# A change to a kernel

A Trainium2 kernel in raw Bass for eight cores. Each change is traced through the code before it is run; then its result is given, and at the end why.

## The inputs

The reference program's inputs, by name, type and shape, before any split over the cores:

~~~text
L0_attn_hidden_states: float32 [1, 2048, 128]
L0_attn_Wq: float32 [128, 128]
L0_attn_bq: float32 [128]
L0_attn_Wk: float32 [128, 128]
L0_attn_bk: float32 [128]
L0_attn_Wv: float32 [128, 128]
L0_attn_bv: float32 [128]
L0_attn_Wo: float32 [128, 128]
L0_attn_bo: float32 [128]
L0_attn_rel_W: float32 [3, 256]
L0_attn_rel_b: float32 [3]
L0_attn_logical_bias: float32 [16, 3]
L0_attn_gate_W: float32 [16, 128]
L0_attn_gate_b: float32 [16]
L0_ffn_Wr1: float32 [128, 64]
L0_ffn_br1: float32 [64]
L0_ffn_ln_scale: float32 [64]
L0_ffn_ln_bias: float32 [64]
L0_ffn_Wr2: float32 [64, 8]
L0_ffn_br2: float32 [8]
L0_ffn_W1: float32 [8, 128, 1024]
L0_ffn_b1: float32 [8, 1024]
L0_ffn_W2: float32 [8, 512, 128]
L0_ffn_b2: float32 [8, 128]
~~~

## The kernel

This version passes the check below. Parts that the changes do not touch are left out, as marked.

~~~python
from contextlib import ExitStack
from dataclasses import dataclass
import concourse.bass as bass
from concourse import mybir
F32 = mybir.dt.float32
F16 = mybir.dt.float16
I32 = mybir.dt.int32
ALU = mybir.AluOpType
ACT = mybir.ActivationFunctionType
AX_X = mybir.AxisListType.X
P = 128
NCORES = 8
S, D = 2048, 128
H, HD = 16, 8
T = S // P
OWN = S // NCORES
QT = OWN // P
NS = 512
FC = S // NS
CT = NS // P
GROUPS, SIDES, GH = 4, 2, 2
SIDE = P // SIDES
# ... lines 23 to 26 left out
UQ = P // GH
UNITS = OWN // UQ
STEPS = UNITS * T
PAIRS = GROUPS * FC
MAXS = SIDES * PAIRS
HPS = H // SIDES
IB = 8
WHOLE_ROWS, ROWS = 4 * IB, 6 * IB
BLOCKS = P // IB // SIDES
HALVES = 2
CW = S // HALVES
JC = CW // P
# ... lines 39 to 42 left out
E, F = 8, 512
FT = F // P
# ... lines 45 to 62 left out
def build(nc, x, consts, w1, w2, out):
    a_dram = nc.dram_tensor("a_parts", [2, OWN, 4, H], F16, kind="Internal").ap()
    p_dram = nc.dram_tensor("p_parts", [QT * HALVES, P, 4, CW], F16, kind="Internal").ap()
# ... lines 66 to 137 left out
def layer(nc, sb, sem, g):
# ... lines 139 to 141 left out
    p_dram, a_dram, w1, w2, out = g["p_dram"], g["a_dram"], g["w1"], g["w2"], g["out"]
    with ExitStack() as ctx:
# ... lines 144 to 167 left out
        gtop = sb("gtop", [P, UNITS, HPS], F32, ctx)
        gparts = sb("gparts", [P, 2, QT, 2, 2, H], F16, ctx)
        ast = sb("ast", [P, QT * BLOCKS, H], F16, ctx)
        diag = sb("diag", [P, IB], F16, ctx)
        acur = sb("acur", [P, QT, BLOCKS * H, IB], F16, ctx)
        ex = sb("ex", [P, QT, 2, 2, NS], F32, ctx)
        prob = sb("prob", [P, QT, HALVES, 2, CW], F32, ctx)
        pp = sb("pp", [P, 2, 4, CW], F16, ctx)
        pst = sb("pst", [P, 2, BLOCKS, CW], F16, ctx)
        pst2 = ex[:, :, :, :, :].rearrange("p t a e n -> p (t a e n)").bitcast(F16).rearrange("p (b k) -> p b k", b=BLOCKS)
        stacks = {(0, 0): pst[:, 0], (0, 1): pst[:, 1], (1, 0): pst2, (1, 1): pst[:, 0]}
        kh = pst[:, 1, 0:2, :].rearrange("p a n -> p (a n)")
        kl = pst[:, 1, 2:4, :].rearrange("p a n -> p (a n)")
        mx = sb("mx", [P, MAXS], F32, ctx)
# ... lines 182 to 186 left out
        xn2 = sb("xn2", [P, QT, D], F32, ctx)
# ... lines 188 to 193 left out
        lgt = sb("lgt", [P, QT, E], F32, ctx)
        pairs = sb("pairs", [P, E, E], F32, ctx)
        same = sb("same", [P, E, E], F32, ctx)
        chosen = sb("chosen", [P, QT, E], F32, ctx)
        row = sb("row", [P, QT], F32, ctx)
        apart = sb("apart", [P, QT, E], F32, ctx)
        wts = sb("wts", [P, QT, E], F32, ctx)
        down_wts = sb("down_wts", [P, QT, E], F32, ctx)
        wtT = sb("wtT", [E, QT, P], F32, ctx)
        b1s = sb("b1s", [P, E, 2 * FT], F32, ctx)
        G = sb("G", [P, PACE, P], F32, ctx)
        hid = sb("hid", [P, 2, FT, P], F32, ctx)
        w1p = prob[:, :, :, :, :].rearrange("p t c r k -> p (t c r k)").bitcast(F16).rearrange(
            "p (e a n) -> p e a n", e=E, a=2)
        w2s = pst[:, 1].rearrange("p b k -> p (b k)").bitcast(F32).rearrange("p (e n d) -> p e n d", e=E, n=FT)
        w1raw = [xs[:, T - 2 * F // D:, :].rearrange("p t d -> p (t d)"), xT[:, S - 2 * F:]]
        names = ["first", "later", "bn", "rs", "xn", "xn_act", "tr", "xt", "kc", "kh", "kl", "units", "w_small", "w_q",
                 "w_nat", "w_rel", "q_ps", "qum", "qud", "qb", "nat_ps", "nat", "turn", "gexp", "w_top", "gate", "gparts", "zero_a", "a_out", "a_in",
# ... lines 212 to 218 stand in the diff
        for c in range(FC):
            s[f"x{c}"] = sem(f"a_x{c}", ctx)
        for half in range(HALVES):
            s[f"k_in{half}"] = sem(f"a_k_in{half}", ctx)
            for w in range(P // UQ):
                for v in range(SIDES):
                    s[f"st_in{half}{w}{v}"] = sem(f"a_st_in{half}{w}{v}", ctx)
                    if half:
                        s[f"st_late{half}{w}{v}"] = sem(f"a_st_late{half}{w}{v}", ctx)
        for w in range(P // UQ):
            s[f"p_out{w}"] = sem(f"a_p_out{w}", ctx)
        for t in range(QT):
            for name in ("ag", "rs", "h", "hrs", "hg", "r", "w"):
                s[f"{name}{t}"] = sem(f"e_{name}{t}", ctx)
# ... lines 233 to 238 stand in the diff
        OWN_QUERIES = (1, 2)
        NATURAL = 3
        BUSY_BANKS = (7, 3)
# ... lines 242 to 244 left out
        HIDDEN = QT * E * FT
# ... lines 246 to 248 left out
        def cols(c):
            return slice(c * NS, (c + 1) * NS)
        def unit(n):
            return divmod(n, P // UQ)
        def relation_sums(t, c):
            half, at = divmod(c, FC // HALVES)
            return prob[:, t, half, :, at * NS:(at + 1) * NS]
        def hidden(n):
            rest, ft = divmod(n, FT)
            t, e = divmod(rest, E)
            return t, e, ft, rest
        WHOLE = slice(0, CW)
        QUARTERS = (slice(0, NS), slice(NS, CW))
        def place(t, c, cols=None):
            return 2 * (0 if (t, c) == (0, 0) else 3 + c if t == 1 else 1 + QUARTERS.index(cols))
        max_banks = (psM[:, 0, :], psM[:, 1, :], psX[:, :])
        def half_of(t, c):
            return t * HALVES + c
        def parts_of(t, c):
            return pp[:, half_of(t, c) % 2].rearrange("p (r n) k -> p r n k", n=2)
        with nc.Block() as block:
            @block.sync
            def _(sp):
                xv = x_view(g["x"])
                for c in range(FC):
                    sp.dma_start(xs[:, CT * c:CT * (c + 1), :], xv[:, CT * c:CT * (c + 1), :]).then_inc(s[f"x{c}"], 16)
                sp.dma_start(cst[:, N_FIRST:], g["consts"][:, N_FIRST:]).then_inc(s["later"], 16)
                def stack_keys(half):
                    sp.wait_ge(s["kl"], 2 * (half + 1))
                    here = slice(half * CW, (half + 1) * CW)
                    for first, part in ((0, kh), (LOW_QUERIES, kh), (LOW_KEYS, kl)):
# ... lines 280 to 316 stand in the diff
                for z in range(2):
                    sp.dma_start(a_dram[z].rearrange("(t p) a h -> p t (a h)", p=P),
                                 gparts[:, z].rearrange("p t r n h -> p t (r n h)")).then_inc(s["a_out"], 16)
                stack_keys(1)
                sp.wait_ge(s["a_out"], 16 * 2)
                sp.wait_ge(s["zero_a"], 1)
                for z in range(2):
                    first, last = ((0, WHOLE_ROWS), (WHOLE_ROWS, ROWS))[z]
                    from_queries = a_dram[z][:, 0:4:1 + z].rearrange("(b v i) a h -> v (i a) b h", v=SIDES, i=IB)
                    for v in range(SIDES):
                        sp.dma_start(ast[v * SIDE + first:v * SIDE + last, :, :], from_queries[v]).then_inc(s["a_in"], 16)
                def load_w1(e):
                    if e == 0:
                        sp.wait_ge(s["xn"], FC * ON_DVE)
                        sp.wait_ge(s["xn_act"], FC * (CT - ON_DVE))
                    elif e == 1:
                        sp.wait_ge(s["kc"], FC)
                        sp.wait_ge(s["v_ps"], FC)
                        sp.wait_ge(s["b_ps"], 3 * FC)
# ... lines 336 to 356 stand in the diff
                sp.wait_ge(s["out"], 16 * QT)
            @block.gpsimd
            def _(pool):
# ... lines 360 to 390 left out
                def diagonal(n):
                    t, w = unit(n)
                    blocks = slice(n * UB, (n + 1) * UB)
                    rows = slice(w * UB * H, (w + 1) * UB * H)
                    nc.gpsimd.tensor_tensor(
                        acur[:, t, rows, :],
                        ast[:, blocks, :].rearrange("p b (h a) -> p (b h) a", a=1).to_broadcast([P, UB * H, IB]),
                        diag[:, :].rearrange("p (a i) -> p a i", a=1).to_broadcast([P, UB * H, IB]),
                        ALU.mult).then_inc(s["acur"], 1)
                def sums(t, c):
                    pool.wait_ge(s["ex"], EXPS * c + 4 * (t + 1))
                    a, added = relation_sums(t, c), s[("add_last", "add1")[t]]
                    nc.gpsimd.tensor_tensor(a, a, ex[:, t, c % 2, :, :], ALU.add).then_inc(added, 1)
                    if t == 1:
                        pool.wait_ge(added, c + 1)
                        nc.gpsimd.tensor_scalar(a, a, CAP, 0.0, ALU.min, ALU.max).then_inc(s["sum1"], 1)
                def lows(t, c, first=0, classes=2, cols=WHOLE):
                    end = first + classes
                    pool.wait_ge(s["hi"], place(t, c, cols) + end)
                    a = parts_of(t, c)
# ... lines 411 to 418 stand in the diff
                def queries(n):
                    full = [P, GROUPS, GH, UQ]
                    mine = qud[:, :, n * UQ:(n + 1) * UQ]
                    nc.gpsimd.tensor_tensor(qb[:, n], mine.rearrange("p g (a i) -> p g a i", a=1).to_broadcast(full),
                                            zm[:, :].rearrange("p (a z b) -> p a z b", a=1, b=1).to_broadcast(full),
                                            ALU.mult).then_inc(s["qb"], 1)
                pool.wait_ge(s["qud"], GROUPS)
                queries(0)
# ... lines 427 to 431 left out
                nc.gpsimd.tensor_tensor(gtop[:, :, :], gate2, dL[:, 2:3, H:].to_broadcast([P, UNITS, HPS]),
# ... lines 433 to 438 left out
                    twice = gated[:, t, :, :].rearrange("p r (a h) -> p r a h", a=1).to_broadcast([P, 2, 2, H])
                    pool.wait_ge(s["gparts"], t + 1)
                    nc.gpsimd.tensor_tensor(gparts[:, 1, t], twice, gparts[:, 0, t], ALU.subtract).then_inc(s["gparts"], 1)
# ... lines 442 to 462 stand in the diff
                b1 = C("b1").rearrange("p (e n) -> p e n", e=E)
                nc.gpsimd.tensor_copy(b1s[:, :, FT:], b1[:, :, FT:]).then_inc(s["b1_sc"], 1)
# ... lines 465 to 471 stand in the diff
                    pool.wait_ge(s["w_hi"], e + 1)
                    nc.gpsimd.tensor_tensor(w1p[:, e, 1, :], raw, w1p[:, e, 0, :], ALU.subtract).then_inc(s["w_lo"], 1)
# ... lines 474 to 485 stand in the diff
            @block.scalar
            def _(act):
                act.dma_start(cst[:, 0:N_FIRST], g["consts"][:, 0:N_FIRST]).then_inc(s["first"], 16)
                act.preload_act_table_set("natural_log_exp_and_others")
                def root(c):
                    rough_root(nc, act, s["rs"], g, slice(CT * c, CT * (c + 1)), ROOT_STEPS * c)
# ... lines 492 to 496 left out
                def tokens(c):
                    act.wait_ge(s["tr"], c + 1)
                    nc.scalar.copy(xT[:, cols(c)], banks[TRANSPOSED[c % 2]]).then_inc(s["xt"], 1)
                def high_keys(c):
                    act.wait_ge(s["kc"], c + 1)
                    nc.scalar.activation(kh[:, cols(c)], banks[KEYS[c]], ACT.Identity, bias=C("bkC")).then_inc(s["kh"], 1)
# ... lines 503 to 518 left out
                def logarithm(t, c, r, cols=WHOLE):
                    act.wait_ge(s[f"sum{t}"], c * FC // HALVES + cols.stop // NS)
                    a = prob[:, t, c, r, cols]
                    nc.scalar.activation(a, a, ACT.Ln, bias=1.0).then_inc(s["ln"], 1)
                def probability(t, c, r, cols=WHOLE):
                    act.wait_ge(s["ln"], place(t, c, cols) + r + 1)
                    a = prob[:, t, c, r, cols]
                    nc.scalar.activation(a, a, ACT.Exp, scale=-1.0).then_inc(s["prob"], 1)
                def highs(t, c, r, cols):
                    act.wait_ge(s["prob"], place(t, c, cols) + r + 1)
                    nc.scalar.copy(parts_of(t, c)[:, r, 0, cols], prob[:, t, c, r, cols]).then_inc(s["hi"], 1)
                def probabilities(t, c, cols=WHOLE):
                    for step in (logarithm, probability, highs):
                        for r in range(2):
                            step(t, c, r, cols)
# ... lines 534 to 564 left out
                probabilities(0, 0)
# ... lines 566 to 570 left out
                def top_columns(n):
# ... lines 572 to 574 left out
                    for z in range(GH):
                        half = slice(z * UQ, (z + 1) * UQ)
                        nc.scalar.activation(
                            shpad[half, :, :].rearrange("p g (v r) -> p g v r", v=SIDES)[:, :, :, SHIFT_ROW + GH + z],
                            gtop[half, n, :].rearrange("p (g v) -> p g v", v=SIDES), ACT.Copy,
                            scale=-1.0).then_inc(s["sh_top"], 1)
                def shift_rows(n):
                    act.wait_ge(s["sh_ps"], n + 1)
                    act.wait_ge(s["qb"], n + 1)
                    row = SIDE + SHIFT_ROW
                    nc.scalar.activation(qb[row:row + SHIFT_ROWS, n].rearrange("p g z i -> p (g z i)"),
                                         psX[row:row + SHIFT_ROWS, :], ACT.Copy,
                                         scale=1.0 / SHIFT_UNIT).then_inc(s["shrow"], 1)
                top_columns(0)
                relation_exps(3, 0)
# ... lines 590 to 596 stand in the diff
                        act.wait_ge(s["av"], k - 1)
                    nc.scalar.activation(ET[:, k % 2, :], psS[:, k % 2, :], ACT.Exp).then_inc(s["exps"], 1)
                def copy_outputs(n):
                    act.wait_ge(s["av"], T * (n + 1))
# ... lines 601 to 603 left out
                def copy_transposed(n):
# ... lines 605 to 608 left out
                    nc.scalar.copy(attT[:, :, w * UQ:(w + 1) * UQ],
                                   psX[0:VP * HD, 2 * P:3 * P].rearrange("p (z i) -> p z i", z=GH)).then_inc(s["aT"], 1)
                def copy_tokens(t):
                    act.wait_ge(s["xt2_ps"], t + 1)
                    nc.scalar.copy(xT2[:, t, :], banks[ROUTE[t]][:, 0:P]).then_inc(s["xt2"], 1)
                    act.wait_ge(s["xt2"], t + 1)
                    nc.scalar.copy(xp[:, 0, t, :], xT2[:, t, :]).then_inc(s["x_hi"], 1)
                def column_root(roots):
                    rough_root(nc, act, s[roots], g, slice(0, 1))
# ... lines 618 to 631 left out
                def gelu(n):
                    t, e, ft, _ = hidden(n)
                    act.wait_ge(s["x2ps"], n + 1)
                    if n == 0:
                        act.wait_ge(s["b1_sc"], 2)
                    if n >= PACE:
                        act.wait_ge(s["hd"], n - PACE + 1)
                    nc.scalar.activation(G[:, n % PACE, :], banks[X2_BANKS[n % PACE]][:, 0:P], ACT.Gelu_apprx_tanh,
# ... lines 640 to 647 stand in the diff
                               ROUTE_AT["router_statistics"] + 1: (column_root, "hrs0")})
                for k in range(STEPS):
                    n, j = divmod(k, T)
                    exps(k)
                    if n > 0 and j == 0:
# ... lines 653 to 665 stand in the diff
                          LAST_AT["router_gelu"]: router_gelu, LAST_AT["copy_hidden"]: copy_hidden,
                          LAST_AT["sigmoid"]: sigmoid}
                for n in range(HIDDEN):
                    gelu(n)
                    if n in beside:
                        beside[n](UNITS - 1 if n == LAST_AT["copy_transposed"] else QT - 1)
            @block.vector
            def _(dve):
                def statistics(c):
# ... lines 675 to 684 left out
                    return slice(CT * c, CT * (c + 1))
                def normalize(c):
                    tiles = slice(CT * c, CT * (c + 1))
# ... lines 688 to 693 left out
                def root(c):
                    newton_root(nc, dve, s["rs"], g, slice(CT * c, CT * (c + 1)), ROOT_STEPS * c)
                def low_keys(c):
                    dve.wait_ge(s["kh"], c + 1)
                    nc.vector.scalar_tensor_tensor(kl[:, cols(c)], banks[KEYS[c]], C("bkC"), kh[:, cols(c)], ALU.add,
# ... lines 699 to 701 left out
                for c in range(FC):
                    if c + 1 < FC:
# ... lines 704 to 708 left out
                    if c + 1 < FC:
# ... lines 710 to 735 left out
                def sums(c):
                    dve.wait_ge(s["ex"], EXPS * c + 4)
                    a = relation_sums(0, c)
                    nc.vector.tensor_tensor(a, a, ex[:, 0, c % 2, :, :], ALU.add).then_inc(s["add0"], 1)
                    dve.wait_ge(s["add0"], c + 1)
                    nc.vector.tensor_scalar(a, a, CAP, None, ALU.min).then_inc(s["sum0"], 1)
                def cap(c):
                    dve.wait_ge(s["add_last"], c - FC // HALVES + 1)
                    a = relation_sums(0, c)
                    nc.vector.tensor_scalar(a, a, CAP, None, ALU.min).then_inc(s["sum0"], 1)
                def maxima(lo, hi):
                    for m in range(lo, min(hi, MAXS)):
                        dve.wait_ge(s["mxs"], m + 1)
                        nc.vector.reduce_max(mx[:, m:m + 1], psM[:, m % 2, :], AX_X).then_inc(s["mxused"], 1)
# ... lines 750 to 754 left out
                def shift(n):
                    dve.wait_ge(s["mxused"], MAXS * (n + 1))
# ... lines 757 to 759 left out
                    for z in range(GH):
                        half = slice(z * UQ, (z + 1) * UQ)
# ... lines 762 to 771 left out
                def normalize(n):
# ... lines 773 to 778 left out
                    for z in range(GH):
                        half = slice(z * UQ, (z + 1) * UQ)
                        nc.vector.tensor_tensor(att[half, :, :].rearrange("p (a r) d -> p a r d", a=VP // VG),
                                                v[half, :, :, z * HD:(z + 1) * HD],
                                                den[half, :, :].rearrange("p a (r b) -> p a r b", b=1)
                                                .to_broadcast([UQ, VP // VG, VG, HD]), ALU.mult).then_inc(s["att"], 1)
# ... lines 785 to 803 left out
                def normalize_tokens(t):
                    dve.wait_ge(s[f"rs{t}"], ROOTED_STEPS[t])
                    nc.vector.tensor_scalar(xn2[:, t, :], xs[:, t, :], mv[:, t, 0:1], rstd[:, t:t + 1],
                                            ALU.subtract, ALU.mult).then_inc(s["xn2"], 1)
                def low_tokens(t):
                    dve.wait_ge(s["x_hi"], t + 1)
                    nc.vector.tensor_tensor(xp[:, 1, t, :], xT2[:, t, :], xp[:, 0, t, :], ALU.subtract).then_inc(s["x_lo"], 1)
                def router_statistics(t):
                    dve.wait_ge(s["h_ps"], t + 1)
# ... lines 813 to 817 left out
                    dve.wait_ge(s["xn2"], t + 1)
# ... lines 819 to 851 left out
                def rank(t):
# ... lines 853 to 856 left out
                    nc.vector.tensor_tensor(l, banks[ROUTE[t]][:, 3 * P:3 * P + E], C("br2"), ALU.add).then_inc(done, 1)
                    dve.wait_ge(done, 1)
                    mine = l.rearrange("p (e a) -> p e a", a=1).to_broadcast([P, E, E])
                    other = l.rearrange("p (a e) -> p a e", a=1).to_broadcast([P, E, E])
                    nc.vector.tensor_tensor(pairs[:, :, :], other, mine, ALU.is_gt).then_inc(done, 1)
                    nc.vector.tensor_tensor(same[:, :, :], other, mine, ALU.is_equal).then_inc(done, 1)
# ... lines 863 to 866 left out
                    nc.vector.tensor_tensor(flat(same), flat(same), C("before"), ALU.mult).then_inc(done, 1)
# ... lines 868 to 877 left out
                def compare(t):
# ... lines 879 to 882 left out
                    nc.vector.scalar_tensor_tensor(apart[:, t, :], l, 2.0, row[:, t:t + 1].to_broadcast([P, E]), ALU.mult,
# ... lines 884 to 897 left out
                def copy_weights(t):
                    dve.wait_ge(s["wT_ps"], t + 1)
                    nc.vector.tensor_copy(wtT[:, t, :], banks[ROUTE[t]][0:E, 0:P]).then_inc(s["wT"], 1)
# ... lines 901 to 905 left out
                def gated_hidden(n):
                    t, e, ft, to = hidden(n)
                    dve.wait_ge(s["x1ps"], n + 1)
                    dve.wait_ge(s["gl"], n + 1)
                    if ft == 0 and to >= 2:
                        dve.wait_ge(s["yps"], to - 1)
                    nc.vector.scalar_tensor_tensor(hid[:, to % 2, ft, :], banks[X1_BANKS[n % PACE]][:, 0:P],
                                                   b1s[:, e, ft:ft + 1], G[:, n % PACE, :], ALU.add,
                                                   ALU.mult).then_inc(s["hd"], 1)
                def gather(to):
                    t, e = divmod(to, E)
# ... lines 917 to 921 left out
                    else:
                        dve.wait_ge(s["acc"], to)
                    nc.vector.scalar_tensor_tensor(xs[:, t, :], banks[SUM_BANK][:, 0:P], down_wts[:, t, e:e + 1], xs[:, t, :],
# ... lines 925 to 932 stand in the diff
                maxima(CAP_AT[0], CAP_AT[1])
                cap(3)
                maxima(CAP_AT[1], MAXS)
                shift(0)
                shift_rows(0)
                dve.wait_ge(s["v"], FC)
                nc.vector.memset(psO[:, :], 0.0).then_inc(s["zero_o"], 1)
                for k in range(STEPS):
                    n, j = divmod(k, T)
                    if n + 1 < UNITS and j == SHIFT_AT:
# ... lines 943 to 945 left out
                    if n + 1 < UNITS and j == SHIFT_AT:
# ... lines 947 to 978 left out
                beside = {LAST_AT["residual"]: residual, LAST_AT["token_statistics"]: token_statistics,
# ... lines 980 to 985 left out
                for n in range(HIDDEN):
                    t, e, ft, to = hidden(n)
# ... lines 988 to 996 left out
            def _(pe):
# ... lines 998 to 1009 left out
                def keys(c):
                    pe.wait_ge(s["xt"], c + 1)
                    nc.tensor.matmul(banks[KEYS[c]], C("wkC"), xT[:, cols(c)], start=True, stop=True).then_inc(s["kc"], 1)
# ... lines 1013 to 1028 left out
                def logits(c, r):
                    row = 3 * c + r
                    if row in OWN_QUERIES:
                        pe.wait_ge(s["qud"], 2 * OWN_QUERIES.index(row) + 2)
                    if row == NATURAL:
                        pe.wait_ge(s["nat"], 3)
                    if row >= 4:
                        before = divmod(row - 4, 3)
                        pe.wait_ge(s["ex"], EXPS * before[0] + ROW_FREE[before[1]])
                    nc.tensor.matmul(banks[row % 4], dJb[:, r, :], xT[:, cols(c)], start=True, stop=True).then_inc(s["b_ps"], 1)
# ... lines 1039 to 1047 left out
                def max_product(n, m, out):
                    c, gr, v = max_of(m)
                    side = slice(v * SIDE, (v + 1) * SIDE)
                    nc.tensor.matmul(out, qb[side, n, gr].rearrange("p z i -> p (z i)"), kst[side, gr, cols(c)],
                                     start=True, stop=True).then_inc(s["mxs"], 1)
                def maxima(lo, hi):
                    for m in range(lo, hi):
                        if m == 0:
                            pe.wait_ge(s["qb"], 1)
                        if m >= 2:
                            pe.wait_ge(s["mxused"], m - 1)
                        max_product(0, m, psM[:, m % 2, :])
# ... lines 1060 to 1064 left out
                def keep_busy(bank, times, width=NS):
                    for _ in range(times):
                        nc.tensor.matmul(banks[bank][:, 0:width], kst[:, 0, 0:P], kst[:, 0, 0:width], start=True, stop=True)
# ... lines 1068 to 1078 left out
                def bias(k, block, v, own):
                    n, j = divmod(k, T)
                    t, w = unit(n)
                    c, jj = divmod(j, JC)
                    rows = v if own else 1 - v
                    side, b, at = slice(rows * SIDE, rows * SIDE + ROWS), w * UB + block, (SIDES * block + rows) * IB
                    return nc.tensor.matmul(score_bank(k, v).rearrange("p (h i) -> p h i", h=HPS)[:, :, at:at + IB],
                                            stacks[t, c][side, b, jj * P:(jj + 1) * P],
                                            acur[side, t, b * H + HPS * v:b * H + HPS * (v + 1), :],
                                            start=own and block == 0, stop=not own and block == UB - 1,
                                            skip_group_check=True)
                def bias_waits(k):
                    n, j = divmod(k, T)
                    t, w = unit(n)
                    c, jj = divmod(j, JC)
                    if j == 0:
                        pe.wait_ge(s["acur"], n + 2)
# ... lines 1096 to 1102 stand in the diff
                        pe.wait_ge(s["ex"], EXPS * FC)
                    if k >= 2:
                        pe.wait_ge(s["exps"], k - 1)
                def own_biases(k):
                    bias_waits(k)
                    for block in range(UB):
                        for v in range(SIDES):
                            bias(k, block, v, True)
                def other_biases(k):
                    pe.wait_ge(s["own"], SIDES * (k + 1))
                    for block in range(UB):
                        for v in range(SIDES):
                            ins = bias(k, block, v, False)
                    ins.then_inc(s["scores"], 1)
                def product(k, gr, v):
                    n, j = divmod(k, T)
                    side = slice(v * SIDE, (v + 1) * SIDE)
# ... lines 1120 to 1124 left out
                def shift_ready(k):
                    n, j = divmod(k, T)
# ... lines 1127 to 1133 left out
                def scores_beside_maxima(k, one, other):
# ... lines 1135 to 1137 left out
                    for block in range(UB):
# ... lines 1139 to 1142 left out
                    for block in range(UB):
# ... lines 1144 to 1178 left out
                def transpose_tokens(t):
                    pe.wait_ge(s["xn2"], t + 1)
                    if t == 0:
                        pe.wait_ge(s["mxused"], MAXS * UNITS)
                    nc.tensor.transpose(banks[ROUTE[t]][:, 0:P], xn2[:, t, :], C("ident")).then_inc(s["xt2_ps"], 1)
                def router_hidden(t):
                    pe.wait_ge(s["xt2"], t + 1)
                    nc.tensor.matmul(banks[ROUTE[t]][:, P:P + R1], xT2[:, t, :], C("wr1"), start=True, stop=True).then_inc(s["h_ps"], 1)
# ... lines 1187 to 1189 left out
                def router_logits(t):
                    pe.wait_ge(s["hT"], t + 1)
                    nc.tensor.matmul(banks[ROUTE[t]][:, 3 * P:3 * P + E], hT[:, t, :], C("wr2")[0:R1, :],
                                     start=True, stop=True).then_inc(s["l_ps"], 1)
                def transpose_weights(t):
                    pe.wait_ge(s[f"w{t}"], 1)
                    nc.tensor.transpose(banks[ROUTE[t]][0:E, 0:P], wts[:, t, :], C("ident")).then_inc(s["wT_ps"], 1)
                def weighted_b2(t):
                    pe.wait_ge(s["wT"], t + 1)
                    nc.tensor.matmul(banks[ROUTE[t]][:, 2 * P:3 * P], wtT[:, t, :], C("b2")[0:E, :],
                                     start=True, stop=True).then_inc(s["b2_ps"], 1)
                def up(n):
                    t, e, ft, _ = hidden(n)
                    if e == 0 and ft == 0:
                        pe.wait_ge(s["x_lo"], t + 1)
                    if t == 0 and ft == 0:
                        pe.wait_ge(s["w_lo"], e + 1)
                    if n < 2:
                        pe.wait_ge(s["exps"], STEPS - 1 + n)
                    if n == 2:
                        pe.wait_ge(s["osb"], UNITS)
                    for half, done, used, bank in ((1, "x2ps", "gl", X2_BANKS[n % PACE]), (0, "x1ps", "hd", X1_BANKS[n % PACE])):
                        if n >= PACE:
                            pe.wait_ge(s[used], n - PACE + 1)
                        here = slice(half * F + ft * P, half * F + (ft + 1) * P)
                        for k, (wpart, xpart) in enumerate(((0, 0), (0, 1), (1, 0))):
                            ins = nc.tensor.matmul(banks[bank][:, 0:P], w1p[:, e, wpart, here], xp[:, xpart, t, :],
                                                   start=k == 0, stop=k == 2)
                        ins.then_inc(s[done], 1)
# ... lines 1219 to 1226 stand in the diff
                    ins = nc.tensor.matmul(banks[SUM_BANK][:, 0:P], hid[:, to % 2, ft, :], w2s[:, e, ft, :],
                                           start=ft == 0, stop=ft == FT - 1)
                    if ft == FT - 1:
# ... lines 1230 to 1237 left out
                pe.wait_ge(s["w_rel"], 3)
                for r in range(3):
                    logits(0, r)
# ... lines 1241 to 1277 stand in the diff
                keep_busy(BUSY_BANKS[1], WARM[1])
                shift_transpose(0)
                keep_busy(BUSY_BANKS[1], WARM[2])
                for k in range(2):
                    own_biases(k)
                beside = {ROUTE_AT["transpose_tokens"]: transpose_tokens, ROUTE_AT["router_hidden"]: router_hidden,
                          ROUTE_AT["transpose_hidden"]: transpose_hidden, ROUTE_AT["router_logits"]: router_logits}
                for k in range(STEPS):
                    n, j = divmod(k, T)
# ... lines 1287 to 1312 left out
                    if n + 1 < UNITS and j == SHIFT_AT:
                        shift_transpose(n + 1)
                    if k in beside:
                        beside[k](0)
# ... lines 1317 to 1324 left out
                beside = {LAST_AT["out_transpose"]: out_transpose, LAST_AT["out_project"]: out_project,
# ... lines 1326 to 1328 left out
                for n in range(2, HIDDEN):
                    t, e, ft, to = hidden(n)
# ... lines 1331 to 1334 left out
                    if n in beside:
                        beside[n](UNITS - 1 if n == LAST_AT["out_transpose"] else QT - 1)
                for part in range(FT):
                    down(QT * E - 1, part)
# ... lines 1339 to 1355 left out
def maxima_jobs():
    at, done, used = [[] for _ in range(STEPS)], MAXS, [MAXS - 1, MAXS, 0]
    for n in range(1, UNITS):
        begin = 0 if n == 1 else T * (n - 2) + SHIFT_AT
# ... lines 1360 to 1372 left out
ROUTE_AT = {"token_statistics": 39, "token_root": 41, "normalize_tokens": 46, "transpose_tokens": 49, "copy_tokens": 49,
# ... lines 1374 to 1376 left out
LAST_AT = {"normalize": 1, "out_transpose": 4, "copy_transposed": 4, "out_project": 5, "residual": 5, "token_statistics": 6,
           "token_root": 7, "normalize_tokens": 13, "transpose_tokens": 15, "copy_tokens": 15, "low_tokens": 16,
           "router_hidden": 17, "router_statistics": 17, "router_variance": 18, "router_root": 19, "normalize_router": 25,
# ... lines 1380 to 1386 stand in the diff
_NAMES = ["attn_Wq", "attn_bq", "attn_Wk", "attn_bk", "attn_Wv", "attn_bv", "attn_Wo", "attn_bo", "attn_rel_W",
          "attn_rel_b", "attn_logical_bias", "attn_gate_W", "attn_gate_b", "ffn_Wr1", "ffn_br1", "ffn_ln_scale",
          "ffn_ln_bias", "ffn_Wr2", "ffn_br2", "ffn_b1", "ffn_b2"]
def kernel(**inputs):
# ... lines 1391 to 1397 left out
    put("wvT", g["attn_Wv"].T)
    def by_tile(a):
        return a.reshape(SIDES, GROUPS, GH, HD, -1)
    put("wkC", by_tile(g["attn_Wk"]).transpose(0, 2, 3, 1, 4).reshape(D, D).T)
    put("bkC", by_tile(g["attn_bk"]).transpose(0, 2, 3, 1, 4).reshape(D, 1))
    wo = g["attn_Wo"].T.reshape(VP, GH, HD, D).transpose(0, 2, 1, 3)
# ... lines 1404 to 1407 left out
    put("gateT", np.concatenate([g["attn_gate_W"], gate_w]).T)
    put("relI", g["attn_rel_W"][:, :D].T)
    put("relJ", g["attn_rel_W"][:, D:].T)
# ... lines 1411 to 1417 left out
    put("wqS", wq_rows.reshape(GROUPS * P, D).T)
    put("bqS", bq_rows.reshape(GROUPS, P).T)
# ... lines 1420 to 1423 left out
    put("gateb2", np.repeat(by_side(g["attn_gate_b"]).reshape(GH, HPS), UQ, axis=0))
    bias = g["attn_logical_bias"]
    sides = np.repeat(by_side(bias).reshape(GH, HPS, 3).transpose(0, 2, 1), UQ, axis=0)
    put("bias", np.concatenate([np.broadcast_to(bias.T, (P, 3, H)), sides], 2).reshape(P, -1))
    bv = g["attn_bv"].reshape(VP, GH, HD).transpose(1, 0, 2)
    put("bv", np.repeat(bv.reshape(GH, VP * HD), UQ, axis=0))
# ... lines 1430 to 1453 left out
~~~

## The check

Each version is built for the chip and then run in the instruction-level simulator with its race detector on. The run must end, and the outputs must be finite and agree with the reference within bounds. A version can fail by a data race, a semaphore race, a deadlock, NaN or inf, wrong values, a read of memory that it has not written, or a refusal by the build. The simulator fills memory that was never written with NaN and refuses most reads of bytes that still belong to an earlier tile.

## Change 1, to the kernel above

~~~diff
--- before.py
+++ after.py
@@ -212,7 +212,7 @@
                  "v_ps", "v", "v_ones", "b_ps", "ex", "add0", "add1", "add_last", "sum0", "sum1", "ln", "prob", "hi", "lo",
                  "acur", "mxs", "mxused", "zero_sh", "sh", "sh_top", "sh_ps", "shrow", "zero_o", "own", "scores",
                  "exps", "av", "osb", "o_ps", "den", "att", "attb", "aT_ps", "aT", "y_ps", "bo", "y", "st",
-                 "w1_in0", "w1_in1", "w2_in", "w_sc", "w_hi", "w_lo", "b1_sc", "xn2", "xt2_ps", "xt2", "x_hi", "x_lo", "h_ps",
+                 "w1_in00", "w1_in01", "w1_in10", "w1_in11", "w2_in", "w_sc", "w_hi", "w_lo", "b1_sc", "xn2", "xt2_ps", "xt2", "x_hi", "x_lo", "h_ps",
                  "gelu_exp", "hT_ps", "hT", "l_ps", "sig", "wd", "wT_ps", "wT", "b2_ps", "b2_in", "x2ps", "x1ps", "gl", "hd",
                  "yps", "acc", "out"]
         s = {name: sem("a_" + name, ctx) for name in names}
@@ -233,6 +233,7 @@
         K_INS = 16 * 3 * SIDES
         UB = UQ // IB // SIDES
         ST_INS = 16 * 2
+        W2_PIECES = 4
         QSCALE = float(HD) ** -0.5
         TRANSPOSED = VALUES = (7, 4)
         KEYS = (5, 6, 7, 4)
@@ -280,37 +281,29 @@
                         for v in range(SIDES):
                             sp.dma_start(kst[v * SIDE + first:v * SIDE + first + PIECE, :, here],
                                          part[v * SIDE:(v + 1) * SIDE, here]).then_inc(s[f"k_in{half}"], 16)
-                def stack_probabilities(t, c, cols=WHOLE, landed="st_in"):
-                    k, made = half_of(t, c), place(t, c, cols) + 2
+                def parts_made(t, c, cols=WHOLE):
+                    made = place(t, c, cols) + 2
                     sp.wait_ge(s["hi"], made)
                     sp.wait_ge(s["lo"], made)
-                    if (t, c) == (0, 1):
-                        for half in range(HALVES):
-                            sp.wait_ge(s[f"k_in{half}"], K_INS)
-                    if (t, c) == (1, 0):
-                        sp.wait_ge(s["sum0"], FC)
-                        sp.wait_ge(s["sum1"], FC)
-                    if (t, c) == (1, 1):
-                        sp.wait_ge(s["scores"], T + JC)
-                    for w in range(P // UQ):
-                        mine = slice(w * UQ, (w + 1) * UQ)
-                        sp.dma_start(p_dram[k, mine, :, cols], pp[mine, k % 2, :, cols]).then_inc(s[f"p_out{w}"], 16)
-                    for w in range(P // UQ):
-                        mine = slice(w * UQ, (w + 1) * UQ)
-                        whole = p_dram[k, mine, :, cols].rearrange("(b v i) a n -> v (i a) b n", v=SIDES, i=IB)
-                        high = p_dram[k, mine, 0:4:2, cols].rearrange("(b v i) r n -> v (i r) b n", v=SIDES, i=IB)
-                        sp.wait_ge(s[f"p_out{w}"], 8 * made)
-                        for v in range(SIDES):
-                            if w > 0:
-                                sp.wait_ge(s[f"{landed}{c}{w - 1}{v}"], ST_INS * (t + 1))
-                            sp.dma_start(stacks[t, c][v * SIDE:v * SIDE + WHOLE_ROWS, w * UB:(w + 1) * UB, cols],
-                                         whole[v]).then_inc(s[f"{landed}{c}{w}{v}"], 16)
-                        for v in range(SIDES):
-                            sp.wait_ge(s[f"{landed}{c}{w}{v}"], ST_INS * t + 16)
-                            sp.dma_start(stacks[t, c][v * SIDE + WHOLE_ROWS:v * SIDE + ROWS, w * UB:(w + 1) * UB, cols],
-                                         high[v]).then_inc(s[f"{landed}{c}{w}{v}"], 16)
+                def write_parts(t, c, w, cols=WHOLE):
+                    k, mine = half_of(t, c), slice(w * UQ, (w + 1) * UQ)
+                    sp.dma_start(p_dram[k, mine, :, cols], pp[mine, k % 2, :, cols]).then_inc(s[f"p_out{w}"], 16)
+                def read_stack(t, c, w, written, cols=WHOLE, landed="st_in"):
+                    k, mine = half_of(t, c), slice(w * UQ, (w + 1) * UQ)
+                    whole = p_dram[k, mine, :, cols].rearrange("(b v i) a n -> v (i a) b n", v=SIDES, i=IB)
+                    high = p_dram[k, mine, 0:4:2, cols].rearrange("(b v i) r n -> v (i r) b n", v=SIDES, i=IB)
+                    blocks = slice(w * UB, (w + 1) * UB)
+                    sp.wait_ge(s[f"p_out{w}"], 16 * written)
                     for v in range(SIDES):
-                        sp.wait_ge(s[f"{landed}{c}{P // UQ - 1}{v}"], ST_INS * (t + 1))
+                        sp.dma_start(stacks[t, c][v * SIDE:v * SIDE + WHOLE_ROWS, blocks, cols],
+                                     whole[v]).then_inc(s[f"{landed}{c}{w}{v}"], 16)
+                    for v in range(SIDES):
+                        sp.wait_ge(s[f"{landed}{c}{w}{v}"], ST_INS * t + 16)
+                        sp.dma_start(stacks[t, c][v * SIDE + WHOLE_ROWS:v * SIDE + ROWS, blocks, cols],
+                                     high[v]).then_inc(s[f"{landed}{c}{w}{v}"], 16)
+                def stack_landed(t, c, w, landed="st_in"):
+                    for v in range(SIDES):
+                        sp.wait_ge(s[f"{landed}{c}{w}{v}"], ST_INS * (t + 1))
                 sp.wait_ge(s["units"], 1)
                 stack_keys(0)
                 sp.wait_ge(s["gparts"], 2 * QT)
@@ -336,21 +329,67 @@
                     else:
                         sp.wait_ge(s["w_lo"], e - 1)
                     for half in range(2):
-                        if half:
-                            sp.wait_ge(s[f"w1_in{e % 2}"], 16 * (2 * (e // 2) + 1))
                         here = slice(half * F, (half + 1) * F)
-                        sp.dma_start(w1raw[e % 2][:, here], w1[e, :, here]).then_inc(s[f"w1_in{e % 2}"], 16)
-                stack_probabilities(0, 0)
-                for cols, landed in zip(QUARTERS, ("st_in", "st_late")):
-                    stack_probabilities(0, 1, cols, landed)
+                        sp.dma_start(w1raw[e % 2][:, here], w1[e, :, here]).then_inc(s[f"w1_in{e % 2}{half}"], 16)
+                    sp.wait_ge(s[f"w1_in{e % 2}0"], 16 * (e // 2 + 1))
+                def load_w2(i):
+                    if i == 0:
+                        sp.wait_ge(s["scores"], 2 * T)
+                    else:
+                        sp.wait_ge(s["w2_in"], 16 * i)
+                    some = slice(i * E // W2_PIECES, (i + 1) * E // W2_PIECES)
+                    sp.dma_start(w2s[:, some], w2[some].rearrange("e (n p) d -> p e n d", p=P)).then_inc(s["w2_in"], 16)
+                parts_made(0, 0)
+                write_parts(0, 0, 0)
+                read_stack(0, 0, 0, 1)
+                write_parts(0, 0, 1)
+                parts_made(0, 1, QUARTERS[0])
+                for half in range(HALVES):
+                    sp.wait_ge(s[f"k_in{half}"], K_INS)
+                stack_landed(0, 0, 0)
+                write_parts(0, 1, 0, QUARTERS[0])
+                read_stack(0, 1, 0, 2, QUARTERS[0])
+                stack_landed(0, 1, 0)
+                read_stack(0, 0, 1, 1)
+                parts_made(0, 1, QUARTERS[1])
+                write_parts(0, 1, 0, QUARTERS[1])
+                stack_landed(0, 0, 1)
+                read_stack(0, 1, 0, 3, QUARTERS[1], "st_late")
+                write_parts(0, 1, 1)
+                stack_landed(0, 1, 0, "st_late")
                 load_w1(0)
+                read_stack(0, 1, 1, 2)
+                stack_landed(0, 1, 1)
+                parts_made(1, 0)
+                write_parts(1, 0, 0)
+                sp.wait_ge(s["sum0"], FC)
+                sp.wait_ge(s["sum1"], FC)
+                read_stack(1, 0, 0, 4)
+                write_parts(1, 0, 1)
+                stack_landed(1, 0, 0)
+                parts_made(1, 1)
+                write_parts(1, 1, 0)
+                sp.wait_ge(s["scores"], JC)
+                read_stack(1, 1, 0, 5)
+                sp.wait_ge(s["p_out1"], 16 * 3)
+                write_parts(1, 1, 1)
+                stack_landed(1, 1, 0)
                 load_w1(1)
-                for c in range(HALVES):
-                    stack_probabilities(1, c)
-                for e in range(2, E):
-                    load_w1(e)
-                sp.wait_ge(s["scores"], 2 * T)
-                sp.dma_start(w2s, w2.rearrange("e (n p) d -> p e n d", p=P)).then_inc(s["w2_in"], 16)
+                read_stack(1, 0, 1, 4)
+                stack_landed(1, 0, 1)
+                load_w1(2)
+                load_w1(3)
+                sp.wait_ge(s["scores"], T + JC)
+                read_stack(1, 1, 1, 4)
+                stack_landed(1, 1, 1)
+                load_w1(4)
+                load_w1(5)
+                load_w2(0)
+                load_w1(6)
+                load_w2(1)
+                load_w1(7)
+                load_w2(2)
+                load_w2(3)
                 for t in range(QT):
                     sp.wait_ge(s["acc"], E * (t + 1))
                     sp.dma_start(out[t * P:(t + 1) * P, :], xs[:, t, :]).then_inc(s["out"], 16)
@@ -411,8 +450,8 @@
                     nc.gpsimd.tensor_tensor(a[:, first:end, 1, cols], prob[:, t, c, first:end, cols], a[:, first:end, 0, cols],
                                             ALU.subtract).then_inc(s["lo"], classes)
                 def highs(t, c):
-                    for w in range(P // UQ):
-                        pool.wait_ge(s[f"p_out{w}"], 16 * (1 + 2 * c))
+                    for w, written in ((0, (1, 3)), (1, (1, 2))):
+                        pool.wait_ge(s[f"p_out{w}"], 16 * written[c])
                     for r in range(2):
                         pool.wait_ge(s["prob"], place(t, c) + r + 1)
                         nc.gpsimd.tensor_copy(parts_of(t, c)[:, r, 0, :], prob[:, t, c, r, :]).then_inc(s["hi"], 1)
@@ -442,21 +481,23 @@
                 sums(1, 0)
                 sums(1, 1)
                 lows(0, 0)
+                sums(0, 2)
                 pool.wait_ge(s["a_in"], 16 * 2 * SIDES)
                 pool.wait_ge(s["acur"], 1)
                 diagonal(0)
-                sums(0, 2)
                 queries(1)
                 sums(0, 3)
-                for cols in QUARTERS:
-                    for r in range(2):
-                        lows(0, 1, r, 1, cols)
+                for r in range(2):
+                    lows(0, 1, r, 1, QUARTERS[0])
                 sums(1, 2)
                 sums(1, 3)
                 diagonal(1)
-                for n in range(2, UNITS):
-                    queries(n)
-                    diagonal(n)
+                queries(2)
+                for r in range(2):
+                    lows(0, 1, r, 1, QUARTERS[1])
+                diagonal(2)
+                queries(3)
+                diagonal(3)
                 nc.gpsimd.tensor_tensor(xs[:, 0:QT, :], xs[:, 0:QT, :],
                                         C("bo").rearrange("p (a d) -> p a d", a=1).to_broadcast([P, QT, D]),
                                         ALU.add).then_inc(s["bo"], 1)
@@ -465,7 +506,8 @@
                 nc.gpsimd.tensor_scalar(b1s[:, :, 0:FT], b1[:, :, 0:FT], WSCALE, 1.0, ALU.mult, ALU.mult).then_inc(s["b1_sc"], 1)
                 def split_w1(e):
                     raw = w1raw[e % 2]
-                    pool.wait_ge(s[f"w1_in{e % 2}"], 32 * (e // 2 + 1))
+                    for half in range(2):
+                        pool.wait_ge(s[f"w1_in{e % 2}{half}"], 16 * (e // 2 + 1))
                     nc.gpsimd.tensor_scalar(raw, raw, WSCALE, 1.0, ALU.mult, ALU.mult).then_inc(s["w_sc"], 1)
                     pool.wait_ge(s["w_sc"], e + 1)
                     nc.gpsimd.tensor_copy(w1p[:, e, 0, :], raw).then_inc(s["w_hi"], 1)
@@ -474,12 +516,11 @@
                 pool.wait_ge(s["lo"], place(1, 0))
                 highs(1, 0)
                 lows(1, 0)
-                for e in range(2):
-                    split_w1(e)
+                split_w1(0)
                 highs(1, 1)
                 lows(1, 1)
                 pool.wait_ge(s["lo"], place(1, 1) + 2)
-                for e in range(2, E):
+                for e in range(1, E):
                     split_w1(e)
                 for roots in ("rs1", "hrs1"):
                     improve_root_beside(nc, pool, s[roots], g, QT - 1)
@@ -590,7 +631,6 @@
                 probabilities(0, 1, QUARTERS[0])
                 values(3)
                 relation_exps(3, 1)
-                probabilities(0, 1, QUARTERS[1])
                 def exps(k):
                     act.wait_ge(s["scores"], k + 1)
                     if k >= 2:
@@ -640,8 +680,9 @@
                                          bias=b1s[:, e, FT + ft:FT + ft + 1], scale=1.0 / WSCALE).then_inc(s["gl"], 1)
                 shift_rows(0)
                 top_columns(1)
-                pieces = [(step, 1, c, r) for c in range(HALVES) for step in (logarithm, probability) for r in range(2)]
-                beside = dict(zip((2, 4, 6, 8, 10, 12, 14, 17), pieces))
+                pieces = [(step, 0, 1, r, QUARTERS[1]) for step in (logarithm, probability, highs) for r in range(2)]
+                pieces += [(step, 1, c, r) for c in range(HALVES) for step in (logarithm, probability) for r in range(2)]
+                beside = dict(zip((0, 1, 2, 3, 4, 5, 7, 8, 10, 11, 13, 15, 17, 19), pieces))
                 beside.update({ROUTE_AT["copy_tokens"]: (copy_tokens, 0), ROUTE_AT["router_gelu"]: (router_gelu, 0),
                                ROUTE_AT["copy_hidden"]: (copy_hidden, 0), ROUTE_AT["sigmoid"]: (sigmoid, 0),
                                ROUTE_AT["token_statistics"] + 1: (column_root, "rs0"),
@@ -653,13 +694,13 @@
                         copy_outputs(n - 1)
                     if n > 0 and j == OUT_TRANSPOSE_AT - 1:
                         copy_transposed(n - 1)
-                    if k in beside:
-                        step, *which = beside[k]
-                        step(*which)
                     if j == SHIFT_AT and n + 1 < UNITS:
                         shift_rows(n + 1)
                         if n + 2 < UNITS:
                             top_columns(n + 2)
+                    if k in beside:
+                        step, *which = beside[k]
+                        step(*which)
                 act.preload_act_table_set("gelu_apprx_tanh_and_others")
                 copy_outputs(UNITS - 1)
                 beside = {LAST_AT["copy_transposed"]: copy_transposed, LAST_AT["copy_tokens"]: copy_tokens,
@@ -925,8 +966,8 @@
                                                    ALU.mult, ALU.add).then_inc(s["acc"], 1)
                 sums(0)
                 low_keys(2)
+                maxima(0, 2)
                 low_keys(3)
-                maxima(0, 2)
                 sums(1)
                 maxima(2, CAP_AT[0])
                 cap(2)
@@ -1096,7 +1137,7 @@
                     if jj == 0:
                         for v in range(SIDES):
                             pe.wait_ge(s[f"st_in{c}{w}{v}"], ST_INS * (t + 1))
-                    if t == 0 and c == 1 and jj == JC // 2:
+                    if n == 0 and c == 1 and jj == JC // 2:
                         for v in range(SIDES):
                             pe.wait_ge(s[f"st_late{c}{w}{v}"], ST_INS)
                     if k == 0:
@@ -1219,8 +1260,9 @@
                 def down(to, ft):
                     t, e = divmod(to, E)
                     pe.wait_ge(s["hd"], FT * to + ft + 1)
+                    if t == 0 and e % (E // W2_PIECES) == 0 and ft == 0:
+                        pe.wait_ge(s["w2_in"], 16 * (e * W2_PIECES // E + 1))
                     if to == 0 and ft == 0:
-                        pe.wait_ge(s["w2_in"], 16)
                         pe.wait_ge(s["b2_in"], 1)
                     if to > 0 and ft == 0:
                         pe.wait_ge(s["acc"], to)
@@ -1241,37 +1283,40 @@
                 tokens(3)
                 keys(2)
                 keys(3)
-                for r in range(3):
-                    logits(1, r)
+                logits(1, 0)
                 pe.wait_ge(s["kl"], 2)
                 pe.wait_ge(s["k_in0"], K_INS)
-                maxima(0, 4)
+                maxima(0, 2)
+                logits(1, 1)
+                logits(1, 2)
+                maxima(2, 4)
                 logits(2, 0)
+                maxima(4, 6)
+                logits(2, 1)
+                maxima(6, 8)
                 pe.wait_ge(s["later"], 16)
                 values(0)
-                maxima(4, 8)
+                maxima(8, 10)
+                logits(2, 2)
+                maxima(10, 13)
                 values(1)
-                maxima(8, 10)
-                logits(2, 1)
-                maxima(10, 12)
-                logits(2, 2)
-                maxima(12, 14)
+                maxima(13, 16)
                 logits(3, 0)
-                maxima(14, 16)
+                pe.wait_ge(s["k_in1"], K_INS)
+                maxima(16, 19)
                 values(2)
-                pe.wait_ge(s["k_in1"], K_INS)
-                maxima(16, 18)
+                maxima(19, 22)
                 logits(3, 1)
-                maxima(18, 20)
+                maxima(22, 25)
                 logits(3, 2)
-                maxima(20, 22)
+                maxima(25, 28)
                 values(3)
                 pe.wait_ge(s["v"], FC - 1)
                 keep_busy(BUSY_BANKS[0], WARM[3])
-                for m in range(22, MAXS):
+                for m in range(28, MAXS):
                     maxima(m, m + 1)
                     if m < MAXS - 1:
-                        keep_busy(BUSY_BANKS[0], WARM[0] + 4 * (m == CAP_AT[1] + 1))
+                        keep_busy(BUSY_BANKS[0], WARM[0])
                 pe.wait_ge(s["v"], FC)
                 pe.wait_ge(s["v_ones"], 1)
                 pe.wait_ge(s["ex"], EXPS * FC)
@@ -1380,7 +1425,7 @@
            "router_gelu": 27, "transpose_hidden": 29, "copy_hidden": 29, "router_logits": 31, "rank": 31, "count": 32,
            "choose": 33, "compare": 34, "sigmoid": 36, "weigh": 37, "transpose_weights": 40, "copy_weights": 40,
            "weighted_b2": 43, "add_b2": 43}
-CAP_AT = (18, 26)
+CAP_AT = (24, 29)
 WARM = (1, 3, 4, 0)
 B2_BEFORE = (LAST_AT["add_b2"] - 2) // FT
 DOWN_AT = ((), (0, 1), (2, 3), ())
~~~

### Trace

1. Hunks in order, no judgement.
- Names: `w1_in0/1` become `w1_in00, w1_in01, w1_in10, w1_in11`.
- `W2_PIECES = 4`.
- SP: `stack_probabilities` becomes `parts_made`, `write_parts`, `read_stack`, `stack_landed`. Touches pp, p_dram, pst, pst2, p_out*, st_in*, st_late*.
- SP: new schedule. w1 loads are interleaved and w2 comes in four pieces on `w2_in`.
- Pool: `highs` thresholds; `sums(0, 2)` earlier; queries, diagonals and `lows` reordered; `split_w1(1)` later, with two waits.
- ACT: second quarter of (0,1) moves into the step loop; 14 pieces with new keys; beside runs after `shift_rows`.
- DVE: `maxima(0, 2)` before `low_keys(3)`; `CAP_AT = (24, 29)`.
- PE: `st_late` only for n == 0; w2 waits by piece; maxima, logits and values interleaved anew; WARM use.

2. Constants: JC = 1024/128 = 8, T = 16, UQ = 64, UB = 64/8/2 = 4, MAXS = 32, ST_INS = 32. `place`: (0,0)=0, (0,1)Q0=2, Q1=4, (1,0)=6, (1,1)=8. The `hi` and `lo` targets are therefore 2, 4, 6, 8, 10.

3. Can a p_out wait be met by a wrong DMA?
- p_out0: (0,0) gives 16, waited as `written` 1. Q0 gives 32, waited 2. Q1 gives 48, waited 3. (1,0) gives 64, waited 4. (1,1) gives 80, waited 5. Each write is issued after the preceding wait.
- p_out1: (0,0) gives 16, waited by `read_stack(0, 0, 1, 1)` before `write_parts(0, 1, 1)` adds to 32. `read_stack(0, 1, 1, 2)` waits 32 before (1,0) adds to 48. `sp.wait_ge(s["p_out1"], 16 * 3)` stands before (1,1) adds to 64. Both last reads wait 64.
No two transfers share one of these semaphores in flight.

4. Does Pool overwrite pp too soon? `highs(1,0)` writes pp[0] after p_out0 >= 16 and p_out1 >= 16, which are the two (0,0) writes. `highs(1,1)` writes pp[1] after p_out0 >= 48 (Q0 and Q1) and p_out1 >= 32 (whole (0,1), w=1). `((0, (1, 3)), (1, (1, 2)))` is exact.

5. Stack landing counts.
- st_in00, st_in01 and st_in11 reach 32 at t=0 and 64 at t=1. st_in10 reaches 32 from Q0, then 64 from (1,1). st_late10 reaches 32 from Q1.
- Inside `read_stack` the second DMA follows `ST_INS * t + 16`.
- Every t=0 use has a `stack_landed` before the t=1 issue: (0,0,0), (0,1,0), (0,0,1), (0,1,1).
- PE at n=0, k=12 waits st_late10. At n=1, k=28 the removed st_late11 wait is covered, because `read_stack(0, 1, 1, 2)` uses `cols=WHOLE` on st_in11, waited at k=24.

6. Stack overwrites.
- pst[:,1] blocks 0:4 hold kh and kl. Both `k_in` waits precede `read_stack(0, 1, 0, ...)`.
- pst2 is ex. `sum0` and `sum1` >= FC precede `read_stack(1, 0, 0, 4)`. sum0 is four: sums(0), sums(1), cap(2), cap(3).
- (1,1) w=0 writes pst[:,0] blocks 0:4, which unit 0 reads in k = 0..7. The wait is `scores >= JC`, that is k=7 finished, and matmuls complete in program order.
- Could unit 1 be reading there? It has w=1, blocks 4:8. Those are overwritten after `scores >= T + JC`, that is k=23.

7. w1.
- Load e >= 2 waits `w_lo >= e - 1`, so split e-2 has finished. Pool waits for both half semaphores, so each half is complete before it reads.
- w1p overlays prob at 4096 B per expert. Expert 0 covers half of prob(0,0), already read by ACT (`hi` 2) and by Pool's own `lows(0, 0)` (`lo` >= 6 waited).
- Experts 1..7 follow `lo >= 10`. Each `lows` waited for its `hi`, which covers the copies too.

8. w2. The region pst[:,1] is 16384 B and serves units 0 and 1 only; `load_w2(0)` waits `scores >= 32`. Piece i waits 16*i before issue. PE waits at e = 0, 2, 4, 6 for 16, 32, 48, 64, which matches slices 2i..2i+2. At t=1 all have been waited for.

9. ACT pieces. There are 6 + 8 = 14 pieces and 14 keys. Q1: logs at k=0,1, exps at 2,3, copies at 4,5. (1,0): 7, 8, 10, 11. (1,1): 13, 15, 17, 19. The order keeps ln at 5, 6, then 7..., as `place + r + 1` asks. `highs` receives its `cols`. The keys stay below 39, so the printed ROUTE_AT entries do not overwrite them.

10. Does the loop starve?
- Pool's Q1 `lows` need hi 6, so ACT at k=5, so scores 6. PE for k=0..11 needs acur 2 (diagonal(0)), st_in00 and st_in10 (Q0), all made before Pool's Q1 work. Then k=12 waits st_late10, whose chain needs only scores 6.
- queries(1) and (2) precede Q1 `lows`, so beside-maxima for units 1 and 2 do not wait on them. Unit 1 needs diagonal(1), also earlier.
- SP's `parts_made(1, 1)` needs prob at k=19. PE there needs only st_in01 and st_in11, read earlier. `load_w1(3)` needs w_lo 2, so split(1), so `lows(1, 1)` and load 1, which SP issued before. Nothing SP issues later is required.
- `load_w2(0)` needs scores 32; unit 2's first stack had landed before that wait.

11. Prologue, PE against DVE.
- PE issues max 0,1 after `kl >= 2`, k_in0 and qb. DVE takes them before low_keys(3) and sums(1). SP's second `stack_keys` waits for kl 4, which follows; stack_keys(0) is earlier on SP.
- sums(1) needs ex 12, so logits(1,1) and (1,2). PE places these before max 2 and stalls only at max 4 (mxused 3), so the order holds.
- cap(2), after max 23, needs Pool sums(0,2), so ex 20, so logits(2,2), issued after max 9.
- PE's max 26 needs mxused 25, after cap(2): nothing circular. cap(3), after max 28, needs ex 28, so logits(3,2), issued before max 25.
- Max 16, the first not covered by the 16 of the first two chunks if numbering is by chunk, follows the `k_in1` wait.
- Pool: sums(0,2) now precedes the `a_in` wait, and its ex does not wait for acur.

12. Does moving `values(0)` behind logits(2,1) and max 7 block ACT? Logits(2,1) waits `ex >= EXPS + ROW_FREE[0]`, and max 7 requires sums(1). Should ACT take values(0) before those exps, the engines would wait in a ring. ACT's early order and ROW_FREE are in left-out lines. The printed tail has values(3) after relation_exps(3,0), and PE still issues values(3) after logits(3,2). The printed lines establish no cycle; this stays an open risk.

13. Banks: values use 7 and 4, logits use 0..3. `keep_busy` on bank 7 follows `v >= FC - 1`, so values(2) has been read. The values' waits on `kl` are left out; low_keys(3) is merely later by two reductions, which a counted wait would absorb.

14. Weighing. No printed fault is found. The riskiest new access is the write of (1,1) w=0 into pst[:,0] while unit 1 may be running, closed by `sp.wait_ge(s["scores"], JC)` and the block split. The residual doubt is a deadlock from the unseen ACT prologue order. The forecast is a pass.

Verdict before the run: it passes the check (chance of passing: 77 in 100).

### Result

The version passed the check. It also gave the right result on a Trainium2 chip.

## Why change 1 passed

A near version deadlocked:

~~~text
DeadlockException: Deadlock detected!
simulate(): machine quiescent with 17 timeline(s) still parked — deadlock:
  core 0 I-1532: parked on SemWait { wait: SyncWait { sync_type: semaphore, id: 145, ant_name: Some("a_mxs"), wait_mode: sem_ge_imm, wait_value: Some(118), wait_reg: None }, receive_overhead_ns: 7 }
  core 0 I-160: parked on SemWait { wait: SyncWait { sync_type: semaphore, id: 142, ant_name: Some("a_hi"), wait_mode: sem_ge_imm, wait_value: Some(10), wait_reg: None }, receive_overhead_ns: 0 }
[cut]
~~~

From that version to this one:

~~~diff
--- before.py
+++ after.py
@@ -517,10 +517,9 @@
                 highs(1, 0)
                 lows(1, 0)
-                for e in range(2):
-                    split_w1(e)
+                split_w1(0)
                 highs(1, 1)
                 lows(1, 1)
                 pool.wait_ge(s["lo"], place(1, 1) + 2)
-                for e in range(2, E):
+                for e in range(1, E):
                     split_w1(e)
                 for roots in ("rs1", "hrs1"):
~~~

The easiest break is the order shared by the SP queue and Pool. SP puts `load_w1(1)` behind `parts_made(1, 1)`, which waits for `hi` and `lo` at `place(1, 1) + 2` = 10. Only Pool's `highs(1, 1)` and `lows(1, 1)` bring them there. `split_w1(1)` waits for `w1_in10` and `w1_in11`, both from `load_w1(1)`. So `split_w1(1)` must follow `highs(1, 1)` on Pool. The lone `split_w1(0)` before `highs(1, 1)`, with `for e in range(1, E)` after `lows(1, 1)`, keeps it so. `split_w1(0)` is harmless there, since `load_w1(0)` is issued before `parts_made(1, 0)`.

The near version ran `for e in range(2)` before `highs(1, 1)`: Pool waited for the load, SP waited for `hi`. Its message shows the SP end: I-160 on `a_hi` >= 10, likely `parts_made(1, 1)`. The wait on `a_mxs` >= 118 is likely DVE's maxima, starved because PE lacks the (1, 1) stack. Pool's own parked wait is not in the printed part.

The rule comes from the code's in-order waits and the message. The kernel before the change could keep `range(2)` because its SP issued `load_w1(1)` ahead of `stack_probabilities(1, c)`. The near version on a chip: not run.

The trace in hindsight. Step 10 decided it, but only in part. It says `load_w1(3)` needs "`lows(1, 1)` and load 1, which SP issued before" and that nothing SP issues later is required, yet it never follows Pool from `split_w1(0)` to `highs(1, 1)`. Step 14 names another access as riskiest.

False, step 10: "PE there needs only `st_in01` and `st_in11`"; `bias_waits` also asks `acur` >= n + 2 = 3 for unit 1, and `exps` >= k - 1.

Step 11's `ex` totals 12, 20 and 28 rest on `EXPS`, whose value is left out, and its max 16 on a guessed numbering. Step 12 rests on left-out ACT lines. The pass settles its doubt about a ring around `values(0)` for this version.

To carry over. When loads and stack transfers are interleaved anew on one queue, list for each load the waits ahead of it, and check that the consumer of that load on another engine does not stand before the instructions that meet those waits.
